# A change to a kernel

A Trainium2 kernel in raw Bass for eight cores. Each change is traced through the code before it is run; then its result is given, and at the end why.

## The inputs

From the reference program:

~~~python
kernel_name = 'mk_seq_preln_d1_jaxref_2048_e6fc28'
def setup_inputs(seed: int = 0):
    np.random.seed(seed)
    _w = jnp.asarray
    def _L0_attn_setup():
        import jax, jax.numpy as jnp
        import numpy as np
        H, KVH, DH = (16, 4, 128)
        EPS = 1e-08
        def _rmsnorm(t, gamma):
            ms = jnp.mean(t * t, axis=-1, keepdims=True)
            return t * jax.lax.rsqrt(ms + EPS) * gamma
        key = jax.random.key(seed)
        ks = jax.random.split(key, 5)
        d = H * DH
        kv_d = KVH * DH
        x = jax.random.normal(ks[0], (2, 2048, d), dtype=jnp.float32)
        Wq = jax.random.normal(ks[1], (d, d), dtype=jnp.float32) * d ** (-0.5)
        Wk = jax.random.normal(ks[2], (d, kv_d), dtype=jnp.float32) * d ** (-0.5)
        Wv = jax.random.normal(ks[3], (d, kv_d), dtype=jnp.float32) * d ** (-0.5)
        Wo = jax.random.normal(ks[4], (d, d), dtype=jnp.float32) * d ** (-0.5)
        q_gamma = jnp.ones((DH,), dtype=jnp.float32)
        k_gamma = jnp.ones((DH,), dtype=jnp.float32)
        return {'x': x, 'Wq': Wq, 'Wk': Wk, 'Wv': Wv, 'Wo': Wo, 'q_gamma': q_gamma, 'k_gamma': k_gamma}
    _L0_attn_in = _L0_attn_setup()
    def _L0_ffn_setup():
        import jax, jax.numpy as jnp
        import numpy as np
        B, S, H, I = (1, 64, 2048, 6144)
        def _quantized_matmul(x, w, scale):
            wq = w.astype(jnp.float8_e4m3fn).astype(x.dtype)
            y = jnp.einsum('bsi,io->bso', x, wq)
            return y * scale
        key = jax.random.key(seed)
        ks = jax.random.split(key, 7)
        return {'x': jax.random.normal(ks[0], (B, S, H), dtype=jnp.float32), 'gate_w': jax.random.normal(ks[1], (H, I), dtype=jnp.float32) * 0.02, 'up_w': jax.random.normal(ks[2], (H, I), dtype=jnp.float32) * 0.02, 'down_w': jax.random.normal(ks[3], (I, H), dtype=jnp.float32) * 0.02, 'gate_scale': jax.random.uniform(ks[4], (I,), dtype=jnp.float32, minval=0.5, maxval=1.5), 'up_scale': jax.random.uniform(ks[5], (I,), dtype=jnp.float32, minval=0.5, maxval=1.5), 'down_scale': jax.random.uniform(ks[6], (H,), dtype=jnp.float32, minval=0.5, maxval=1.5)}
    _L0_ffn_in = _L0_ffn_setup()
    _d = {
        "L0_attn_x": _L0_attn_in["x"],
        "L0_attn_Wq": _L0_attn_in["Wq"],
        "L0_attn_Wk": _L0_attn_in["Wk"],
        "L0_attn_Wv": _L0_attn_in["Wv"],
        "L0_attn_Wo": _L0_attn_in["Wo"],
        "L0_attn_q_gamma": _L0_attn_in["q_gamma"],
        "L0_attn_k_gamma": _L0_attn_in["k_gamma"],
        "L0_ffn_gate_w": _L0_ffn_in["gate_w"],
        "L0_ffn_up_w": _L0_ffn_in["up_w"],
        "L0_ffn_down_w": _L0_ffn_in["down_w"],
        "L0_ffn_gate_scale": _L0_ffn_in["gate_scale"],
        "L0_ffn_up_scale": _L0_ffn_in["up_scale"],
        "L0_ffn_down_scale": _L0_ffn_in["down_scale"],
    }
    _x0 = _d["L0_attn_x"]
    _d["L0_attn_x"] = jax.random.normal(jax.random.fold_in(jax.random.key(seed), 1), (4, 4096, 2048), dtype=_x0.dtype)
    del _x0
    return _d
~~~

## The kernel

This version passes the check below. Parts that the changes do not touch are left out, as marked.

~~~python
import numpy as np
import concourse.bass as bass
import concourse.mybir as mybir
from concourse.bass_utils import run_bass_kernel_spmd
F32 = mybir.dt.float32
BF16 = mybir.dt.bfloat16
FP8 = mybir.dt.float8e4
U8 = mybir.dt.uint8
AF = mybir.ActivationFunctionType
ALU = mybir.AluOpType
AX = mybir.AxisListType
D = 2048
DC = 16
S = 4096
NT = 8
KVH = 4
TOK = 2048
NSLOT = 32
II = 6144
NICG = 48
ICH = 24
KB = 1024
SB0 = 16512
SM_SCALE = 128.0 ** -0.5
C_OFF = 36.0
# ... lines 26 to 29 left out
def steps_before(g):
    qc, hg = divmod(g, 8)
# ... lines 32 to 95 left out
def sums_before(g):
    qc, hg = divmod(g, 8)
# ... lines 98 to 110 left out
def _build():
    nc = bass.Bass("TRN2", target_bir_lowering=False)
    x = nc.dram_tensor("x", [S, D], F32, kind="ExternalInput").ap()
    wq = nc.dram_tensor("wq", [D, D], F32, kind="ExternalInput").ap()
    wk = nc.dram_tensor("wk", [D, 512], F32, kind="ExternalInput").ap()
    wv = nc.dram_tensor("wv", [D, 512], F32, kind="ExternalInput").ap()
    wo = nc.dram_tensor("wo", [D, D], F32, kind="ExternalInput").ap()
    gw = nc.dram_tensor("gw", [D, II], F32, kind="ExternalInput").ap()
    uw = nc.dram_tensor("uw", [D, II], F32, kind="ExternalInput").ap()
    dw = nc.dram_tensor("dw", [II, D], F32, kind="ExternalInput").ap()
# ... lines 121 to 126 left out
    dsc = nc.dram_tensor("dsc", [1, D], F32, kind="ExternalInput").ap()
    idm = nc.dram_tensor("idm", [128, 128], F32, kind="ExternalInput").ap()
    msk = nc.dram_tensor("msk", [128, 512], F32, kind="ExternalInput").ap()
    out = nc.dram_tensor("out", [TOK, D], F32, kind="ExternalOutput").ap()
    x1d = nc.dram_tensor("x1d", [TOK, D], F32, kind="Internal").ap()
    wqd = nc.dram_tensor("wqd", [8, 128, DC * 256], BF16, kind="Internal").ap()
    wod = nc.dram_tensor("wod", [4, 2, 128, 8 * 512], BF16, kind="Internal").ap()
    xnd = nc.dram_tensor("xnd", [2, 128, DC * 512], BF16, kind="Internal").ap()
    def sb(name, cols, dt, at):
        return nc.alloc_sbuf_tensor_at(name, [128, cols], dt, offset=SB0 + at)
    semaphore = nc.alloc_semaphore
    khat = sb("khat", KVH * S, BF16, 0)
    vtok = sb("vtok", 32 * 512, BF16, 32 * KB)
    XT = [sb(f"xnT{i}", DC * 512, BF16, (64 + 16 * i) * KB) for i in range(3)]
    wqs = [sb(f"wqs{i}", DC * 256, BF16, (186 + 8 * i) * KB) for i in range(2)]
    small = 202 * KB
    ident = sb("ident", 128, BF16, small)
    ones = sb("ones", 128, BF16, small + 256)
    mask = sb("mask", 512, BF16, small + 512)
    gs_sb = sb("gs_sb", NICG, F32, small + 1536)
    us_sb = sb("us_sb", NICG, F32, small + 1728)
    mv = sb("mv", 64, F32, small + 1920)
    rstd = sb("rstd", 32, F32, small + 2176)
# ... lines 150 to 153 left out
    st2 = sb("st2", 16 * 24, F32, small + 2816)
    mv2 = sb("mv2", 32, F32, small + 4352)
    ln2 = sb("ln2", 16, F32, small + 4480)
    rstd2 = sb("rstd2", 16, F32, small + 4544)
    gq = sb("gq", 1, F32, small + 4672)
    gk = sb("gk", 1, F32, small + 4704)
    gg = sb("gg", 1, F32, small + 4736)
    biasC = sb("biasC", 1, F32, small + 4768)
    eps5 = sb("eps5", 1, F32, small + 4800)
    eps8 = sb("eps8", 1, F32, small + 4832)
    gmax = sb("gmax", 1, F32, small + 4864)
    psS = [nc.alloc_psum_tensor(f"psS{i}", [128, 1024], F32) for i in range(2)]
    psAV = nc.alloc_psum_tensor("psAV", [128, 1024], F32)
    psF = [nc.alloc_psum_tensor(f"psF{i}", [128, 512], F32) for i in range(2)]
    bank = [psS[0][:, 0:512], psS[0][:, 512:1024], psS[1][:, 0:512], psS[1][:, 512:1024],
            psAV[:, 0:512], psAV[:, 512:1024], psF[0][:, :], psF[1][:, :]]
    def blocks8(ap):
        return ap.rearrange("p (c f) -> p c f", c=8)
    def pair(ap):
        return ap.rearrange("p (h f) -> p h f", h=2)
    const_in = semaphore("const_in")
    cast_in = semaphore("cast_in")
    wq_in = [semaphore(f"wq_in{i}") for i in range(2)]
    wq4_in = [semaphore(f"wq4_in{i}") for i in range(2)]
    gu_in = [semaphore(f"gu_in{i}") for i in range(2)]
    x1_out = [semaphore(f"x1_out{i}") for i in range(3)]
    xs_out = [semaphore(f"xs_out{i}") for i in range(2)]
    wq23 = [sb(f"wq23_{i}", DC * 256, BF16, (112 + 8 * i) * KB) for i in range(2)]
    def wq_slice(g):
        return wq23[g - 2] if g in (2, 3) else wqs[g % 2]
# ... lines 184 to 199 stand in the diff
    d_gam = semaphore("d_gam")
# ... lines 201 to 216 stand in the diff
    def tile_of(u):
        return NT - 1 - u
# ... lines 219 to 248 stand in the diff
            pool.wait_ge(t_k, KVH * NT)
            for g in (2, 3):
                pool.dma_start(out=wq_slice(g)[:, :],
# ... lines 252 to 280 stand in the diff
                if c >= 2:
                    pe.wait_ge(a_kr, c - 1)
# ... lines 283 to 320 stand in the diff
            dve.memset(eps5[:, :], 1e-5)
            dve.memset(eps8[:, :], 1e-8).then_inc(d_const, 1)
            def stats(n):
                dve.wait_ge(x_in[n % 3], 16 * (n // 3 + 1))
                if n:
                    dve.wait_ge(d_stat, n)
                for j in range(4):
                    dve.bn_stats(bnp[:, 6 * j:6 * j + 6], xrow[n % 3][:, j * 512:(j + 1) * 512]).then_inc(d_bn, 1)
                r = 4 * tile_of(n // 4) + n % 4
                dve.wait_ge(d_bn, 4 * n + 4)
                dve.bn_aggr(mv[:, 2 * r:2 * r + 2], bnp[:, :]).then_inc(d_stat, 1)
# ... lines 332 to 350 stand in the diff
                t = tile_of(u)
                dve.scalar_tensor_tensor(khat[:, kvh * S + t * 512:kvh * S + (t + 1) * 512], KVB[kvh], gg[:, 0:1],
                                         krs[c % 2][:, :], ALU.mult, ALU.mult).then_inc(d_khat, 1)
            stats(0)
# ... lines 355 to 395 stand in the diff
        def _(act):
            def std(n):
                r = 4 * tile_of(n // 4) + n % 4
                act.wait_ge(d_stat, n + 1)
                if n == 0:
                    act.wait_ge(d_const, 1)
                act.activation(out=lnv[:, r:r + 1], in_=mv[:, 2 * r + 1:2 * r + 2], func=AF.Ln,
# ... lines 403 to 417 stand in the diff
                if c >= 2:
                    act.wait_ge(t_ks, c - 1)
                act.activation(out=ksq[c % 2][:, :], in_=KVB[kvh], func=AF.Square).then_inc(a_sq, 1)
            def key_std(u, kvh):
                c = KVH * u + kvh
                act.wait_ge(t_ks, c + 1)
                act.activation(out=KSB[c % 2], in_=KSB[c % 2], func=AF.Ln, bias=eps8[:, 0:1], scale=1.0 / 128).then_inc(a_kl, 1)
                act.wait_ge(a_kl, c + 1)
                if c >= 2:
                    act.wait_ge(d_khat, c - 1)
                act.activation(out=krs[c % 2][:, :], in_=KSB[c % 2], func=AF.Exp, scale=-0.5).then_inc(a_kr, 1)
            def value(u, j):
                kb = 4 * tile_of(u) + j
                act.wait_ge(t_v, 4 * u + j + 1)
                act.activation(out=vtok[:, kb * 512:(kb + 1) * 512], in_=KVB[j], func=AF.Copy).then_inc(a_v, 1)
# ... lines 433 to 439 stand in the diff
                square(u, 0)
                if ahead:
# ... lines 442 to 470 stand in the diff
    acc = [sb(f"acc{i}", 1024, BF16, (152 + 2 * i) * KB) for i in range(2)]
    av = sb("av", 1024, F32, 156 * KB)
    qraw = sb("qraw", 1024, F32, 160 * KB)
    qsq = sb("qsq", 1024, BF16, 164 * KB)
    qr = sb("qr", 1024, F32, 168 * KB)
    qh = [sb(f"qh{i}", 1024, BF16, at_kb * KB) for i, at_kb in enumerate((172, 174, 166))]
    rl = sb("rl", 1024, F32, 176 * KB)
    pc = [sb(f"pc{i}", 512, F32, (180 + 2 * i) * KB) for i in range(3)]
    yrow = [sb(f"yrow{i}", 1024, F32, (186 + 4 * i) * KB) for i in range(2)]
    yn = [sb(f"yn{i}", 1024, BF16, (194 + 2 * i) * KB) for i in range(4)]
    yT = [sb(f"yT{i}", DC * 512, BF16, at_kb * KB) for i, at_kb in enumerate((80, 96, 64, 144))]
    gbuf = [sb(f"gbuf{i}", DC * 256, U8, (160 + 8 * i) * KB) for i in range(2)]
    ubuf = [sb(f"ubuf{i}", DC * 256, U8, (164 + 8 * i) * KB) for i in range(2)]
    fuse_lo = sb("fuse_lo", 32 * 1024, BF16, 0)
    fuse_hi = sb("fuse_hi", 16 * 1024, BF16, 112 * KB)
    gact = [sb(f"gact{i}", 512, BF16, (198 + i) * KB) for i in range(2)]
    dbuf = [sb(f"dbuf{i}", 8 * 512, U8, (186 + 4 * i) * KB) for i in range(3)]
    dsB = sb("dsB", D, F32, 80 * KB)
    oc = [sb(f"oc{i}", 512, F32, (88 + 2 * i) * KB) for i in range(6)]
    ot = [sb(f"ot{i}", 512, F32, (100 + 2 * i) * KB) for i in range(4)]
    GB = bank[0:2]
    UB = bank[2:4]
    def fuse(i):
        return fuse_lo[:, i * 1024:(i + 1) * 1024] if i < 32 else fuse_hi[:, (i - 32) * 1024:(i - 31) * 1024]
    xr_in = [semaphore(f"xr_in{i}") for i in range(2)]
    wo_in = [semaphore(f"wo_in{i}") for i in range(2)]
    pc_in = [semaphore(f"pc_in{i}") for i in range(3)]
    yr_in = [semaphore(f"yr_in{i}") for i in range(2)]
    p_res = semaphore("p_res")
# ... lines 500 to 519 left out
    def piece(w):
        chunk, k = divmod(w, 16)
# ... lines 522 to 527 left out
    t_u = semaphore("t_u")
# ... lines 529 to 534 left out
    def out_at(y):
        hf, q = divmod(y, 32)
        fc, tb = divmod(q, 8)
        return 8 * hf + tb, fc
    with nc.Block() as blk:
        @blk.sync
        def _(sp):
            def store(w):
                ob, cb, p = piece(w)
                sp.wait_ge(d_fill, wo_no(w) + 1)
                sp.dma_start(out=x1d[ob * 128:(ob + 1) * 128, cb * 512:(cb + 1) * 512], in_=pc[p][:, :]).then_inc(x1_out[p], 16)
            for g in range(8):
                if g in (2, 3):
                    sp.wait_ge(wq4_in[g - 2], 16)
                    sp.dma_start(out=wqd[g], in_=wq_slice(g)[:, :]).then_inc(wq4_out, 16)
                else:
                    sp.wait_ge(wq_in[g % 2], 16 if g < 2 else 16 * (g // 2))
                    sp.dma_start(out=wqd[g], in_=wq_slice(g)[:, :]).then_inc(wq_out[g % 2], 16)
            for w in range(64):
                if w in (0, 16):
                    i = w // 16
                    sp.wait_ge(t_fill, q_no(8 * i + 7) + 2)
                    sp.wait_ge(xs_out[1 - i], 16)
                    sp.dma_start(out=XT[1 + i][:, :], in_=xnd[i]).then_inc(xr_in[i], 16)
                ob, cb, p = piece(w)
                if w >= 3:
                    sp.wait_ge(x1_out[p], 16 * (w // 3))
                    sp.wait_ge(d_bn2, w - 2)
                r = own_row(ob)
                sp.dma_start(out=pc[p][:, :], in_=x[r * 128:(r + 1) * 128, cb * 512:(cb + 1) * 512]).then_inc(pc_in[p], 16)
                if w < 16 and w % 4 == 1:
                    for h in range(2):
                        sp.wait_ge(wo_in[h], 16 * (w // 4 + 1))
                        sp.dma_start(out=wod[w // 4, h], in_=wos[h][:, :]).then_inc(wo_out[h], 16)
# ... lines 569 to 572 left out
            def final(y):
                ob, fc = out_at(y)
                sp.wait_ge(d_out, y + 1)
                sp.dma_start(out=out[ob * 128:(ob + 1) * 128, fc * 512:(fc + 1) * 512], in_=ot[y % 4][:, :]).then_inc(out_done[y % 4], 16)
            for p in range(3):
                sp.wait_ge(x1_out[p], 16 * ((63 - p) // 3 + 1))
            sp.wait_ge(t_u, 2 * NICG)
            sp.dma_start(out=dsB[:, :], in_=dsc.broadcast_to([128, D])).then_inc(ds_in, 16)
            for y in range(64):
                ob, fc = out_at(y)
                if y >= 6:
                    sp.wait_ge(d_out, y - 5)
                sp.dma_start(out=oc[y % 6][:, :], in_=x1d[ob * 128:(ob + 1) * 128, fc * 512:(fc + 1) * 512]).then_inc(oc_in[y % 6], 16)
# ... lines 586 to 589 left out
            for i in range(4):
                sp.wait_ge(out_done[i], 16 * 16)
        @blk.gpsimd
        def _(pool):
            def load_wq(g):
# ... lines 595 to 598 left out
                c = g % 8
                if g < 10:
                    pool.wait_ge(wq_out[g % 2], 16 * (g // 2 - 1))
                if g < 8:
                    pool.dma_start(out=wq_slice(g)[:, :],
                                   in_=wq[:, c * 256:(c + 1) * 256].rearrange("(dc p) f -> p dc f", p=128)).then_inc(wq_in[g % 2], 16)
                else:
                    if g == 8:
                        pool.wait_ge(wq4_out, 32)
                        pool.wait_ge(wq_out[0], 48)
                        pool.wait_ge(wq_out[1], 48)
                    pool.dma_start(out=wq_slice(g)[:, :], in_=wqd[c]).then_inc(wq_in[g % 2], 16)
            def load_wo(cb):
                if cb:
                    pool.wait_ge(t_fill, wo_no(4 * cb - 1) + 1)
                c = cb % 4
                for h in range(2):
                    if cb < 4:
                        if cb:
                            pool.wait_ge(wo_out[h], 16 * cb)
                        pool.dma_start(out=wos[h][:, :],
                                       in_=wo[h * 1024:(h + 1) * 1024, c * 512:(c + 1) * 512].rearrange("(hd p) f -> p hd f", p=128)
                                       ).then_inc(wo_in[h], 16)
                    else:
                        if cb == 4:
                            pool.wait_ge(wo_out[h], 64)
                        pool.dma_start(out=wos[h][:, :], in_=wod[c, h]).then_inc(wo_in[h], 16)
            def residual(w):
                ob, cb, p = piece(w)
                r = own_row(ob)
# ... lines 629 to 643 stand in the diff
                if sl < 3:
                    pool.wait_ge(t_fill, tp_no(31) + 1)
                else:
                    fc3, ic3 = divmod(sl - 3, 6)
                    if ic3 == 5:
                        pool.wait_ge(t_dn, 8 * fc3 + 8)
                    else:
                        pool.wait_ge(t_dws, 5 * fc3 + ic3 + 1)
                pool.dma_start(out=dbuf[sl % 3].bitcast(FP8)[:, :],
                               in_=dw[ic * 1024:(ic + 1) * 1024, fc * 512:(fc + 1) * 512].rearrange("(k p) f -> p k f", p=128)
                               ).then_inc(dw_in[sl % 3], 16)
            load_wo(0)
            load_wq(4)
            load_wq(5)
            for g in range(3, NSLOT):
                if g + 3 < NSLOT:
                    load_wq(g + 3)
                if g >= 8:
                    residual(2 * g - 16)
                    residual(2 * g - 15)
                    if g % 2:
                        load_wo((g - 7) // 2)
                if g == 30:
                    pool.wait_ge(d_qh, NSLOT)
                    pool.wait_ge(t_ring, score_entry(29, 31) + 1)
                    gate_up(0, 0)
            pool.wait_ge(t_ring, score_entry(31, 31) + 1)
            gate_up(0, 1)
            for hf in range(2):
                for ich in range(2, ICH):
                    if hf == 0 and ich < 18:
                        residual(46 + ich)
                        if ich in (5, 9, 13):
                            load_wo(12 + (ich - 1) // 4)
                    gate_up(hf, ich)
                    if ich >= ICH - 3:
# ... lines 680 to 687 stand in the diff
                qc = g // 8
                if g % 8 == 0 and qc >= 2:
                    pe.wait_ge(xr_in[qc - 2], 16)
                if g in (2, 3):
                    pe.wait_ge(wq4_in[g - 2], 16)
                elif g < 2:
                    pe.wait_ge(wq_in[g], 16)
                else:
                    pe.wait_ge(wq_in[g % 2], 16 * (g // 2))
                for hd in range(2):
                    f = q_no(g) + hd
                    if f >= 2:
                        pe.wait_ge(d_fill, f - 1)
                    for dc in range(DC):
                        mm = pe.matmul(psF[f % 2][:, :], wq_slice(g)[:, dc * 256 + hd * 128:dc * 256 + (hd + 1) * 128],
                                       XT[X_BUF[qc]][:, dc * 512:(dc + 1) * 512], start=dc == 0, stop=dc == DC - 1)
                        if dc == DC - 1:
                            mm.then_inc(t_fill, 1)
                        yield
            def output(w):
                chunk, k = divmod(w, 16)
                cb, tok = divmod(k, 4)
                f = wo_no(w)
                pe.wait_ge(d_fill, f - 1)
                if k == 0:
                    pe.wait_ge(d_at, 8 * (chunk + 1))
                for h in range(DC):
                    if h % 8 == 0:
                        pe.wait_ge(wo_in[h // 8], 16 * (4 * chunk + cb + 1))
                    mm = pe.matmul(psF[f % 2][:, :], at[chunk % 2][:, h * 512 + tok * 128:h * 512 + (tok + 1) * 128],
                                   wos[h // 8][:, (h % 8) * 512:(h % 8 + 1) * 512],
                                   start=h == 0, stop=h == DC - 1)
                    if h == DC - 1:
                        mm.then_inc(t_fill, 1)
                    yield
            def transposed(k):
# ... lines 724 to 727 left out
                for c in range(8):
                    mm = pe.transpose(psF[f % 2].bitcast(BF16)[:, c * 128:(c + 1) * 128], src[:, c * 128:(c + 1) * 128], ident[:, :])
                    if c == 7:
                        mm.then_inc(t_fill, 1)
# ... lines 732 to 746 left out
            def query_sums(g):
# ... lines 748 to 751 left out
                for hd in range(2):
                    mm = pe.matmul(psS[e % 2][:, hd * 512:(hd + 1) * 512], ones[:, :], qsq[:, hd * 512:(hd + 1) * 512],
                                   start=True, stop=True)
                mm.then_inc(t_ring, 1)
            def scores(g, s):
                qc, hg = divmod(g, 8)
# ... lines 758 to 763 left out
                for hd in range(2):
                    mm = pe.matmul(psS[e % 2][:, hd * 512 + c0:(hd + 1) * 512],
                                   khat[:, (hg // 2) * S + kb * 128:(hg // 2) * S + (kb + 1) * 128],
                                   qh[g % 3][:, hd * 512 + c0:(hd + 1) * 512], start=True, stop=True)
                mm.then_inc(t_ring, 1)
            def weigh(g, s):
                qc, hg = divmod(g, 8)
# ... lines 771 to 778 left out
                for hd in range(2):
                    mm = pe.matmul(psAV[:, hd * 512 + c0:(hd + 1) * 512],
                                   vtok[:, kb * 512 + (hg // 2) * 128:kb * 512 + (hg // 2 + 1) * 128],
                                   pr[n % 4][:, hd * 512 + c0:(hd + 1) * 512], start=s == 0, stop=s == k - 1)
                mm.then_inc(t_av, 1)
            def weight_sums(g):
# ... lines 785 to 788 left out
                for hd in range(2):
                    for b in range(nb):
                        mm = pe.matmul(psS[e % 2][:, hd * 512:(hd + 1) * 512], ones[:, :],
                                       acc[b][:, hd * 512:(hd + 1) * 512], start=b == 0, stop=b == nb - 1)
                mm.then_inc(t_ring, 1)
# ... lines 794 to 815 left out
            for hf in range(2):
                for ich in range(ICH):
                    w = ich % 2
                    pe.wait_ge(gu_in[w], 32 * (hf * (ICH // 2) + ich // 2 + 1))
                    if ich == 0:
                        if hf == 0:
# ... lines 822 to 826 left out
                    for sub in range(2):
                        for tc2 in range(2):
                            n = ((hf * ICH + ich) * 2 + sub) * 2 + tc2
                            if n >= 2:
                                pe.wait_ge(d_fuse, n - 1)
                            for dc in range(DC):
                                mm = pe.matmul(GB[n % 2],
                                               gbuf[w].bitcast(FP8)[:, dc * 256 + sub * 128:dc * 256 + (sub + 1) * 128],
                                               yT[2 * hf + tc2][:, dc * 512:(dc + 1) * 512],
                                               start=dc == 0, stop=dc == DC - 1)
                            mm.then_inc(t_g, 1)
                            for dc in range(DC):
                                mm = pe.matmul(UB[n % 2],
                                               ubuf[w].bitcast(FP8)[:, dc * 256 + sub * 128:dc * 256 + (sub + 1) * 128],
                                               yT[2 * hf + tc2][:, dc * 512:(dc + 1) * 512],
                                               start=dc == 0, stop=dc == DC - 1)
                            mm.then_inc(t_u, 1)
                        if hf == 0 and sub == 0 and ich < 16:
                            fill(output(48 + ich), 16)
                    if hf == 0:
                        for k in range(16, 32):
                            if tp_slice(k) == ich:
                                fill(transposed(k), 8)
                pe.wait_ge(d_fuse, 2 * NICG * (hf + 1))
                for fc in range(4):
                    for ic in range(6):
                        sl = 24 * hf + 6 * fc + ic
                        pe.wait_ge(dw_in[sl % 3], 16 * (sl // 3 + 1))
                        for tb in range(8):
                            y = 32 * hf + 8 * fc + tb
# ... lines 857 to 861 left out
                            for k in range(8):
                                i = 8 * ic + k
                                mm = pe.matmul(bank[tb], fuse(i)[:, tb * 128:(tb + 1) * 128],
                                               dbuf[sl % 3].bitcast(FP8)[:, k * 512:(k + 1) * 512],
                                               start=ic == 0 and k == 0, stop=ic == 5 and k == 7)
                            if ic == 5:
                                mm.then_inc(t_dn, 1)
                            elif tb == 7:
                                mm.then_inc(t_dws, 1)
        @blk.vector
        def _(dve):
# ... lines 873 to 880 left out
            def query_out(g, hd):
# ... lines 882 to 886 left out
                if hd:
# ... lines 888 to 890 left out
                    dve.tensor_tensor(qsq[:, :], qraw[:, :], qraw[:, :], ALU.mult).then_inc(d_qsq, 1)
            def query_hat(g):
# ... lines 893 to 895 left out
                dve.tensor_tensor(qh[g % 3][:, :], qraw[:, :], qr[:, :], ALU.mult).then_inc(d_qh, 1)
            def output_out(w):
# ... lines 898 to 901 left out
                dve.tensor_tensor(pc[p][:, :], psF[f % 2][:, :], pc[p][:, :], ALU.add).then_inc(d_fill, 1)
                dve.wait_ge(d_fill, f + 1)
                dve.bn_stats(st2[:, ob * 24 + cb * 6:ob * 24 + cb * 6 + 6], pc[p][:, :]).then_inc(d_bn2, 1)
            def masked(g, s):
# ... lines 906 to 908 left out
                dve.tensor_tensor(tile, tile, pair(mask[:, (s % 2) * 256:(s % 2 + 1) * 256]), ALU.mult).then_inc(d_mask, 1)
            def sum_up(g, s):
# ... lines 911 to 917 left out
                if s % 16 == 1:
                    if s == 1 and g:
                        dve.wait_ge(t_ring, sum_entry(g - 1) + 1)
                    dve.tensor_tensor(a, pair(pr[(n - 1) % 4][:, :])[:, :, c0:512], p, ALU.add).then_inc(d_sum, 1)
                else:
                    dve.wait_ge(d_sum, sum_no(g, s) - 1)
                    dve.tensor_tensor(a, a, p, ALU.add).then_inc(d_sum, 1)
# ... lines 925 to 929 left out
            def attend(g):
                qc, hg = divmod(g, 8)
# ... lines 932 to 938 left out
                dve.tensor_tensor(at[qc % 2][:, 2 * hg * 512:(2 * hg + 2) * 512], av[:, :], rl[:, :], ALU.mult).then_inc(d_at, 1)
# ... lines 940 to 942 left out
            def second_apply(k):
                b, h = divmod(k, 2)
# ... lines 945 to 949 left out
                dve.tensor_scalar(src[:, :], yrow[k % 2][:, :], mv2[:, 2 * b:2 * b + 1], rstd2[:, b:b + 1],
                                  ALU.subtract, ALU.mult).then_inc(d_apply2, 1)
            def transposed_out(k):
                b, h = divmod(k, 2)
                f = tp_no(k)
                dve.wait_ge(t_fill, f + 1)
                dst = yT[b // 4][:, :].rearrange("p (dc t) -> p dc t", dc=DC)
                dve.tensor_copy(dst[:, 8 * h:8 * h + 8, (b % 4) * 128:(b % 4 + 1) * 128],
                                blocks8(psF[f % 2].bitcast(BF16)[:, 0:1024])).then_inc(d_fill, 1)
# ... lines 959 to 991 left out
            for hf in range(2):
                for icg in range(NICG):
                    for tc2 in range(2):
                        n = (hf * NICG + icg) * 2 + tc2
                        dve.wait_ge(t_u, n + 1)
                        dve.wait_ge(a_silu, n + 1)
                        dve.scalar_tensor_tensor(fuse(icg)[:, tc2 * 512:(tc2 + 1) * 512],
                                                 UB[n % 2], us_sb[:, icg:icg + 1], gact[n % 2][:, :],
                                                 ALU.mult, ALU.mult).then_inc(d_fuse, 1)
                    ich = icg // 2
                    if hf == 0 and icg % 2 == 0:
                        if ich < 16:
                            output_out(48 + ich)
                        if ich == 15:
                            for b in range(12, 16):
                                second_mean(b, 64)
                        for k in range(16, 32):
                            if tp_slice(k) == ich:
                                second_apply(k)
                    elif hf == 0:
                        for k in range(16, 32):
                            if tp_slice(k) == ich:
                                transposed_out(k)
                for q in range(32):
                    y = 32 * hf + q
# ... lines 1017 to 1022 left out
                    dve.tensor_tensor(ot[y % 4][:, :], bank[q % 8], dsB[:, fc * 512:(fc + 1) * 512], ALU.mult).then_inc(d_mul, 1)
                    dve.wait_ge(d_mul, y + 1)
                    dve.wait_ge(oc_in[y % 6], 16 * (y // 6 + 1))
                    dve.tensor_tensor(ot[y % 4][:, :], ot[y % 4][:, :], oc[y % 6][:, :], ALU.add).then_inc(d_out, 1)
        @blk.scalar
        def _(act):
            def query_std(g):
                e = q_entry(g)
                act.wait_ge(t_ring, e + 1)
                act.activation(out=psS[e % 2][:, :], in_=psS[e % 2][:, :], func=AF.Ln,
# ... lines 1033 to 1036 left out
                act.activation(out=qr[:, :], in_=psS[e % 2][:, :], func=AF.Exp, scale=-0.5).then_inc(a_ring, 1)
            def weights(g, s):
# ... lines 1039 to 1044 left out
                act.activation(out=pair(pr[n % 4][:, :])[:, :, c0:512], in_=pair(psS[e % 2][:, :])[:, :, c0:512],
                               func=AF.Exp, bias=biasC[:, 0:1], scale=SM_SCALE).then_inc(a_ring, 1)
            def weight_inv(g):
                e = sum_entry(g)
                act.wait_ge(t_ring, e + 1)
                act.activation(out=psS[e % 2][:, :], in_=psS[e % 2][:, :], func=AF.Ln, scale=1.0).then_inc(a_log, 1)
# ... lines 1051 to 1053 left out
                act.activation(out=rl[:, :], in_=psS[e % 2][:, :], func=AF.Exp, scale=-1.0).then_inc(a_ring, 1)
# ... lines 1055 to 1061 left out
            def load_row(k):
                b, h = divmod(k, 2)
# ... lines 1064 to 1094 left out
            for hf in range(2):
                for icg in range(NICG):
                    for tc2 in range(2):
                        n = (hf * NICG + icg) * 2 + tc2
# ... lines 1099 to 1103 left out
                    if hf == 0 and icg == 32:
                        second_std(2)
                    if hf == 0 and icg % 2:
# ... lines 1107 to 1119 left out
def kernel(L0_attn_x, L0_attn_Wq, L0_attn_Wk, L0_attn_Wv, L0_attn_Wo,
# ... lines 1121 to 1125 left out
    shared = {
        "wq": f32(L0_attn_Wq), "wk": f32(L0_attn_Wk), "wv": f32(L0_attn_Wv), "wo": f32(L0_attn_Wo),
        "gw": f32(L0_ffn_gate_w), "uw": f32(L0_ffn_up_w), "dw": f32(L0_ffn_down_w),
# ... lines 1129 to 1132 left out
        "dsc": f32(L0_ffn_down_scale).reshape(1, D),
        "idm": np.eye(128, dtype=np.float32),
# ... lines 1135 to 1137 left out
    for c in range(8):
        b, p = c // 2, c % 2
        xb = x[b].reshape(32, 128, D)[_block_order(p)].reshape(S, D)
        in_maps.append({"x": np.ascontiguousarray(xb), "msk": _host_mask(p), **shared})
    res = run_bass_kernel_spmd(nc, in_maps, core_ids=list(range(8)))
    outp = np.empty((4, S, D), np.float32)
# ... lines 1144 to 1150 left out
~~~

## The check

Each version is built for the chip and then run in the instruction-level simulator with its race detector on. The run must end, and the outputs must be finite and agree with the reference within bounds. A version can fail by a data race, a semaphore race, a deadlock, NaN or inf, wrong values, a read of memory that it has not written, or a refusal by the build. The simulator fills memory that was never written with NaN and refuses most reads of bytes that still belong to an earlier tile. The race detector takes semaphore waits and drains, with what follows from them, as order. Queue order serves between TensorE's matmuls and transposes, except in the row-tile case below; on another engine it does not order a compute instruction's write after an earlier compute instruction's read, whatever the distance. It also counts as data races, when nothing orders them, two engines on one PSUM bank and 32-partition quadrant, reads included; two matmuls from different row tiles of one tiling mode into one bank and quadrant; and two Pool instructions in which different Q7 cores both read or both write the same 16 partitions, the cores being counted from each operand's start partition. A wait on an engine's compute instruction covers its earlier compute instructions. Most reads of SBUF or PSUM bytes last written under another tensor's name are refused, padding included.

## Change 1, to the kernel above

~~~diff
--- before.py
+++ after.py
@@ -184,16 +184,15 @@
     wk_sb = sb("wk_sb", DC * 512, BF16, 112 * KB)
     wv_sb = sb("wv_sb", DC * 512, BF16, 128 * KB)
     xrow = [sb(f"xrow{i}", D, F32, (144 + 8 * i) * KB) for i in range(3)]
-    xn = [sb(f"xn{i}", D, BF16, (168 + 4 * i) * KB) for i in range(2)]
+    xn = [sb(f"xn{i}", D, BF16, at_kb * KB) for i, at_kb in enumerate((168, 172, 182))]
     ksq = [sb(f"ksq{i}", 512, BF16, (176 + i) * KB) for i in range(2)]
     krs = [sb(f"krs{i}", 512, F32, (178 + 2 * i) * KB) for i in range(2)]
-    gqB = sb("gqB", 128, F32, 182 * KB)
-    gkB = sb("gkB", 128, F32, 182 * KB + 512)
-    tpA = psS[0].bitcast(BF16)[:, 0:1024]
-    tpB = psS[0].bitcast(BF16)[:, 1024:2048]
+    gqB = sb("gqB", 128, F32, 0)
+    gkB = sb("gkB", 128, F32, 512)
     KVB = bank[2:6]
     KSB = bank[6:8]
     x_in = [semaphore(f"x_in{i}") for i in range(3)]
+    xt_in = [semaphore(f"xt_in{i}") for i in range(4)]
     wk_in = [semaphore(f"wk_in{i}") for i in range(4)]
     wv_in = [semaphore(f"wv_in{i}") for i in range(4)]
     d_const = semaphore("d_const")
@@ -201,16 +200,13 @@
     d_bn = semaphore("d_bn")
     d_stat = semaphore("d_stat")
     d_apply = semaphore("d_apply")
-    d_evac = semaphore("d_evac")
     d_khat = semaphore("d_khat")
     a_ln = semaphore("a_ln")
     a_rstd = semaphore("a_rstd")
-    a_evac = semaphore("a_evac")
     a_sq = semaphore("a_sq")
     a_kl = semaphore("a_kl")
     a_kr = semaphore("a_kr")
     a_v = semaphore("a_v")
-    t_tp = semaphore("t_tp")
     t_k = semaphore("t_k")
     t_v = semaphore("t_v")
     t_ks = semaphore("t_ks")
@@ -219,30 +215,46 @@
     with nc.Block() as blk:
         @blk.sync
         def _(sp):
+            def load_x(n):
+                r = 4 * tile_of(n // 4) + n % 4
+                if n >= 3:
+                    sp.wait_ge(d_apply, n - 2)
+                sp.dma_start(out=xrow[n % 3][:, :], in_=x[r * 128:(r + 1) * 128, :]).then_inc(x_in[n % 3], 16)
+            def transpose(n):
+                u, i = divmod(n, 4)
+                sp.wait_ge(d_apply, n + 1)
+                if u >= 3:
+                    sp.wait_ge(t_v, 4 * (u - 2))
+                if u in (4, 6):
+                    sp.wait_ge(xs_out[0 if u == 4 else 1], 16)
+                dst = XT[u % 3][:, :].rearrange("p (dc t) -> p dc t", dc=DC)
+                sp.dma_start_transpose(out=dst[:, :, i * 128:(i + 1) * 128], in_=xn[n % 3][:, :]).then_inc(xt_in[i], 16)
+            for n in range(3):
+                load_x(n)
             for ap_out, ap_in in ((gq, qg), (gk, kg), (gs_sb, gs), (us_sb, us)):
                 sp.dma_start(out=ap_out[:, :], in_=ap_in).then_inc(const_in, 16)
             sp.dma_start(out=gqB[:, :], in_=qgr.broadcast_to([128, 128])).then_inc(const_in, 16)
             sp.dma_start(out=gkB[:, :], in_=kgr.broadcast_to([128, 128])).then_inc(const_in, 16)
             for n in range(4 * NT):
-                u, i = divmod(n, 4)
-                r = 4 * tile_of(u) + i
-                if n >= 3:
-                    sp.wait_ge(d_apply, n - 2)
-                sp.dma_start(out=xrow[n % 3][:, :], in_=x[r * 128:(r + 1) * 128, :]).then_inc(x_in[n % 3], 16)
-                if n in (12, 20):
-                    sp.wait_ge(d_evac, n - 4)
-                    sp.wait_ge(a_evac, n - 4)
-                    sp.dma_start(out=xnd[1 if n == 12 else 0], in_=XT[(n // 4 - 2) % 3][:, :]).then_inc(xs_out[n // 20], 16)
+                if n + 3 < 4 * NT:
+                    load_x(n + 3)
+                transpose(n)
+                if n in (9, 17):
+                    u = n // 8 * 2 - 1
+                    for i in range(4):
+                        sp.wait_ge(xt_in[i], 16 * (u + 1))
+                    sp.dma_start(out=xnd[1 if n == 9 else 0], in_=XT[u % 3][:, :]).then_inc(xs_out[n // 17], 16)
         @blk.gpsimd
         def _(pool):
-            pool.dma_start(out=ident[:, :], in_=idm).then_inc(cast_in, 16)
-            pool.dma_start(out=mask[:, :], in_=msk).then_inc(cast_in, 16)
             for j in range(4):
                 pool.dma_start(out=wk_sb[:, j * 2048:(j + 1) * 2048],
                                in_=wk[j * 512:(j + 1) * 512, :].rearrange("(dc p) f -> p dc f", p=128)).then_inc(wk_in[j], 16)
             for j in range(4):
                 pool.dma_start(out=wv_sb[:, j * 2048:(j + 1) * 2048],
                                in_=wv[j * 512:(j + 1) * 512, :].rearrange("(dc p) f -> p dc f", p=128)).then_inc(wv_in[j], 16)
+            pool.dma_start(out=ident[:, :], in_=idm).then_inc(cast_in, 16)
+            pool.dma_start(out=mask[:, :], in_=msk).then_inc(cast_in, 16)
+            pool.wait_ge(t_k, KVH)
             for g in range(2):
                 pool.dma_start(out=wq_slice(g)[:, :],
                                in_=wq[:, g * 256:(g + 1) * 256].rearrange("(dc p) f -> p dc f", p=128)).then_inc(wq_in[g], 16)
@@ -252,29 +264,19 @@
                                in_=wq[:, g * 256:(g + 1) * 256].rearrange("(dc p) f -> p dc f", p=128)).then_inc(wq4_in[g - 2], 16)
         @blk.tensor
         def _(pe):
-            def transposes(n):
-                pe.wait_ge(d_apply, n + 1)
-                if n == 0:
-                    pe.wait_ge(cast_in, 32)
-                else:
-                    pe.wait_ge(d_evac, n)
-                    pe.wait_ge(a_evac, n)
-                for dc in range(DC):
-                    dst = (tpA if dc < 8 else tpB)[:, (dc % 8) * 128:(dc % 8 + 1) * 128]
-                    mm = pe.transpose(dst, xn[n % 2][:, dc * 128:(dc + 1) * 128], ident[:, :])
-                mm.then_inc(t_tp, 1)
-            def keys(u, kvh):
-                if kvh == 0:
-                    pe.wait_ge(d_evac, 4 * (u + 1))
-                    pe.wait_ge(a_evac, 4 * (u + 1))
+            def tile_in(u):
+                for i in range(4):
+                    pe.wait_ge(xt_in[i], 16 * (u + 1))
+            def keys(u, kvh, dcs=range(DC)):
+                if kvh == 0 and dcs[0] == 0:
+                    tile_in(u)
                 if u:
                     pe.wait_ge(a_v, 4 * (u - 1) + kvh + 1)
-                for dc in range(DC):
-                    if u == 0 and kvh == 0 and dc % 4 == 0:
-                        pe.wait_ge(wk_in[dc // 4], 16)
+                for dc in dcs:
                     mm = pe.matmul(KVB[kvh], wk_sb[:, dc * 512 + kvh * 128:dc * 512 + (kvh + 1) * 128],
                                    XT[u % 3][:, dc * 512:(dc + 1) * 512], start=dc == 0, stop=dc == DC - 1)
-                mm.then_inc(t_k, 1)
+                if dc == DC - 1:
+                    mm.then_inc(t_k, 1)
             def key_sums(u, kvh):
                 c = KVH * u + kvh
                 pe.wait_ge(a_sq, c + 1)
@@ -283,38 +285,38 @@
                 if c == 0:
                     pe.wait_ge(d_const, 1)
                 pe.matmul(KSB[c % 2], ones[:, :], ksq[c % 2][:, :], start=True, stop=True).then_inc(t_ks, 1)
-            def values(u, j):
-                pe.wait_ge(d_khat, KVH * u + j + 1)
-                for dc in range(DC):
-                    if u == 0 and j == 0 and dc % 4 == 0:
-                        pe.wait_ge(wv_in[dc // 4], 16)
+            def values(u, j, dcs=range(DC)):
+                if dcs[0] == 0:
+                    pe.wait_ge(d_khat, KVH * u + j + 1)
+                for dc in dcs:
                     mm = pe.matmul(KVB[j], XT[u % 3][:, dc * 512 + j * 128:dc * 512 + (j + 1) * 128],
                                    wv_sb[:, dc * 512:(dc + 1) * 512], start=dc == 0, stop=dc == DC - 1)
-                mm.then_inc(t_v, 1)
-            for n in range(4):
-                transposes(n)
-            for u in range(NT):
-                ahead = u + 1 < NT
+                if dc == DC - 1:
+                    mm.then_inc(t_v, 1)
+            for part in range(4):
+                pe.wait_ge(wk_in[part], 16)
+                for kvh in range(KVH):
+                    keys(0, kvh, range(4 * part, 4 * part + 4))
+            key_sums(0, 0)
+            key_sums(0, 1)
+            for part in range(4):
+                pe.wait_ge(wv_in[part], 16)
+                for j in range(4):
+                    values(0, j, range(4 * part, 4 * part + 4))
+                    if part == 0 and j < 2:
+                        key_sums(0, j + 2)
+            for u in range(1, NT):
                 keys(u, 0)
                 keys(u, 1)
                 key_sums(u, 0)
-                if ahead:
-                    transposes(4 * u + 4)
                 keys(u, 2)
                 key_sums(u, 1)
-                if ahead:
-                    transposes(4 * u + 5)
                 keys(u, 3)
                 key_sums(u, 2)
-                if ahead:
-                    transposes(4 * u + 6)
                 values(u, 0)
                 key_sums(u, 3)
-                values(u, 1)
-                if ahead:
-                    transposes(4 * u + 7)
-                values(u, 2)
-                values(u, 3)
+                for j in range(1, 4):
+                    values(u, j)
         @blk.vector
         def _(dve):
             dve.memset(ones[:, :], 1.0)
@@ -332,19 +334,10 @@
             def apply(n):
                 r = 4 * tile_of(n // 4) + n % 4
                 dve.wait_ge(a_rstd, n + 1)
-                if n >= 2:
-                    dve.wait_ge(t_tp, n - 1)
-                dve.tensor_scalar(xn[n % 2][:, :], xrow[n % 3][:, :], mv[:, 2 * r:2 * r + 1], rstd[:, r:r + 1],
+                if n >= 3:
+                    dve.wait_ge(xt_in[(n - 3) % 4], 16 * ((n - 3) // 4 + 1))
+                dve.tensor_scalar(xn[n % 3][:, :], xrow[n % 3][:, :], mv[:, 2 * r:2 * r + 1], rstd[:, r:r + 1],
                                   ALU.subtract, ALU.mult).then_inc(d_apply, 1)
-            def evacuate(n):
-                u, i = divmod(n, 4)
-                dve.wait_ge(t_tp, n + 1)
-                if u >= 3:
-                    dve.wait_ge(t_v, 4 * (u - 2))
-                if u in (4, 6):
-                    dve.wait_ge(xs_out[0 if u == 4 else 1], 16)
-                dst = XT[u % 3][:, :].rearrange("p (dc t) -> p dc t", dc=DC)
-                dve.tensor_copy(dst[:, 0:8, i * 128:(i + 1) * 128], blocks8(tpA)).then_inc(d_evac, 1)
             def khat_of(u, kvh):
                 c = KVH * u + kvh
                 dve.wait_ge(a_kr, c + 1)
@@ -355,41 +348,22 @@
             for n in range(4):
                 apply(n)
                 stats(n + 1)
-                if n == 0:
-                    dve.wait_ge(const_in, 96)
-                    dve.tensor_tensor(gg[:, :], gq[:, :], gk[:, :], ALU.mult)
-                    dve.tensor_tensor(gqB[:, :], gqB[:, :], gkB[:, :], ALU.mult).then_inc(d_gam, 1)
-                    dve.wait_ge(d_gam, 1)
-                    dve.tensor_reduce(gmax[:, :], gqB[:, :], AX.X, ALU.max, apply_absolute_value=True).then_inc(d_gam, 1)
-                    dve.wait_ge(d_gam, 2)
-                    dve.tensor_scalar(biasC[:, :], gmax[:, :], -(128.0 ** 0.5), C_OFF, ALU.mult, ALU.add).then_inc(d_gam, 1)
-                    dve.wait_ge(d_gam, 3)
-                evacuate(n)
+            dve.wait_ge(const_in, 96)
+            dve.tensor_tensor(gg[:, :], gq[:, :], gk[:, :], ALU.mult)
+            dve.tensor_tensor(gqB[:, :], gqB[:, :], gkB[:, :], ALU.mult).then_inc(d_gam, 1)
+            dve.wait_ge(d_gam, 1)
+            dve.tensor_reduce(gmax[:, :], gqB[:, :], AX.X, ALU.max, apply_absolute_value=True).then_inc(d_gam, 1)
+            dve.wait_ge(d_gam, 2)
+            dve.tensor_scalar(biasC[:, :], gmax[:, :], -(128.0 ** 0.5), C_OFF, ALU.mult, ALU.add).then_inc(d_gam, 1)
+            dve.wait_ge(d_gam, 3)
             for u in range(NT):
-                n = 4 * u + 4
-                ahead = u + 1 < NT
-                if ahead:
-                    apply(n)
-                    stats(n + 1)
-                    evacuate(n)
-                khat_of(u, 0)
-                if ahead:
-                    apply(n + 1)
-                    stats(n + 2)
-                    evacuate(n + 1)
-                khat_of(u, 1)
-                if ahead:
-                    apply(n + 2)
-                    stats(n + 3)
-                    evacuate(n + 2)
-                khat_of(u, 2)
-                if ahead:
-                    apply(n + 3)
-                    if u + 2 < NT:
-                        stats(n + 4)
-                khat_of(u, 3)
-                if ahead:
-                    evacuate(n + 3)
+                for i in range(4):
+                    n = 4 * u + 4 + i
+                    if n < 4 * NT:
+                        apply(n)
+                    if n + 1 < 4 * NT:
+                        stats(n + 1)
+                    khat_of(u, i)
             dve.tensor_scalar(ra[:, :], rstd[:, :], 1.0, None, ALU.add)
             dve.tensor_tensor(rb[:, :], mv[:, :].rearrange("p (r two) -> p r two", two=2)[:, :, 0], rstd[:, :], ALU.mult)
         @blk.scalar
@@ -403,15 +377,6 @@
                                bias=eps5[:, 0:1], scale=1.0).then_inc(a_ln, 1)
                 act.wait_ge(a_ln, n + 1)
                 act.activation(out=rstd[:, r:r + 1], in_=lnv[:, r:r + 1], func=AF.Exp, scale=-0.5).then_inc(a_rstd, 1)
-            def evacuate(n):
-                u, i = divmod(n, 4)
-                act.wait_ge(t_tp, n + 1)
-                if u >= 3:
-                    act.wait_ge(t_v, 4 * (u - 2))
-                if u in (4, 6):
-                    act.wait_ge(xs_out[0 if u == 4 else 1], 16)
-                dst = XT[u % 3][:, :].rearrange("p (dc t) -> p dc t", dc=DC)
-                act.activation(out=dst[:, 8:16, i * 128:(i + 1) * 128], in_=blocks8(tpB), func=AF.Copy).then_inc(a_evac, 1)
             def square(u, kvh):
                 c = KVH * u + kvh
                 act.wait_ge(t_k, c + 1)
@@ -433,7 +398,6 @@
             std(0)
             for n in range(4):
                 std(n + 1)
-                evacuate(n)
             for u in range(NT):
                 n = 4 * u + 4
                 ahead = u + 1 < NT
@@ -442,29 +406,20 @@
                     std(n + 1)
                 square(u, 1)
                 key_std(u, 0)
-                if ahead:
-                    evacuate(n)
                 square(u, 2)
                 if ahead:
                     std(n + 2)
                 key_std(u, 1)
-                if ahead:
-                    evacuate(n + 1)
                 square(u, 3)
                 if ahead:
                     std(n + 3)
                 key_std(u, 2)
-                if ahead:
-                    evacuate(n + 2)
                 value(u, 0)
                 key_std(u, 3)
                 if u + 2 < NT:
                     std(n + 4)
-                value(u, 1)
-                if ahead:
-                    evacuate(n + 3)
-                value(u, 2)
-                value(u, 3)
+                for j in range(1, 4):
+                    value(u, j)
     at = [sb("at0", DC * 512, BF16, 64 * KB), sb("at1", DC * 512, BF16, 112 * KB)]
     wos = [sb(f"wos{i}", 8 * 512, BF16, (128 + 8 * i) * KB) for i in range(2)]
     pr = [sb(f"pr{i}", 1024, BF16, (144 + 2 * i) * KB) for i in range(4)]
@@ -629,15 +584,23 @@
                 pool.wait_ge(pc_in[p], 16 * (w // 3 + 1))
                 pool.tensor_scalar(pc[p][:, :], pc[p][:, :], ra[:, r:r + 1], rb[:, r:r + 1],
                                    ALU.mult, ALU.subtract).then_inc(p_res, 1)
-            def gate_up(hf, ich):
+            def gate(hf, ich):
                 c = hf * ICH + ich
                 if c >= 2:
                     pool.wait_ge(t_u, 4 * (c - 1))
-                cols = slice(ich * 256, (ich + 1) * 256)
                 pool.dma_start(out=gbuf[ich % 2].bitcast(FP8)[:, :],
-                               in_=gw[:, cols].rearrange("(dc p) f -> p dc f", p=128)).then_inc(gu_in[ich % 2], 16)
+                               in_=gw[:, ich * 256:(ich + 1) * 256].rearrange("(dc p) f -> p dc f", p=128)
+                               ).then_inc(gu_in[ich % 2], 16)
+            def up(hf, ich):
+                c = hf * ICH + ich
+                if c >= 2:
+                    pool.wait_ge(t_u, 4 * (c - 1))
                 pool.dma_start(out=ubuf[ich % 2].bitcast(FP8)[:, :],
-                               in_=uw[:, cols].rearrange("(dc p) f -> p dc f", p=128)).then_inc(gu_in[ich % 2], 16)
+                               in_=uw[:, ich * 256:(ich + 1) * 256].rearrange("(dc p) f -> p dc f", p=128)
+                               ).then_inc(gu_in[ich % 2], 16)
+            def gate_up(hf, ich):
+                gate(hf, ich)
+                up(hf, ich)
             def down(hf, n):
                 sl = 24 * hf + n
                 fc, ic = divmod(n, 6)
@@ -680,8 +643,10 @@
                         down(hf, ich - (ICH - 3))
                 for n in range(3, 24):
                     down(hf, n)
-                    if hf == 0 and n in (12, 16):
-                        gate_up(1, (n - 12) // 4)
+                    if hf == 0 and n in (8, 14):
+                        gate(1, (n - 8) // 6)
+                    if hf == 0 and n in (11, 17):
+                        up(1, (n - 11) // 6)
         @blk.tensor
         def _(pe):
             def query(g):
~~~

### Trace

**Step 1. The diff, hunk by hunk.**
- Tensors: `xn` gets a third buffer at 182 KB; `gqB`/`gkB` move to offsets 0 and 512; `tpA`/`tpB` go; `xt_in[0..3]` is new.
- Semaphores `d_evac`, `a_evac`, `t_tp` go.
- SP: `load_x`, `transpose` (DMA transpose of `xn[n % 3]` into `XT[u % 3]`), and the `xnd` stores at n = 9 and 17.
- Pool: `ident` and `mask` loads move after the weights; `wait_ge(t_k, KVH)` comes before the `wq` loads.
- PE: PE transposes go; `keys` and `values` take `dcs`; tile 0 runs in four parts over dc.
- DVE: `apply` waits on `xt_in`; `evacuate` goes; the gamma block follows the first four applies.
- ACT: `evacuate` goes; the rest keeps its order.
- Second block: `gate_up` splits into `gate` and `up`; the prefetches move to n = 8, 11, 14, 17.

**Step 2. Do the moved tensors overlap anything live?**
`xn[2]` is 2048 × 2 = 4096 bytes, 182 to 186 KB. `wqs[0]` starts at 186 KB, `krs[1]` ends at 182 KB. `gqB` and `gkB` occupy bytes 0 to 1023, which belong to `khat` tile t = 0, kvh = 0. `tile_of(u)` is 7 − u, so those bytes are written at u = 7. The last `gqB` read is the `tensor_reduce`, and `dve.wait_ge(d_gam, 2)` follows it on the same engine. Later reads of `khat` there follow a `khat` write. Clean.

**Step 3. Can `xt_in[i]` be met by the wrong transposes?**
Transposes n and n + 4 share `xt_in[n % 4]`. Transpose n + 4 waits `d_apply` ≥ n + 5, so apply(n + 4) has run, and apply(n + 3) before it. apply(n + 3) waited `xt_in[n % 4]` ≥ 16·(n//4 + 1), the full count of transpose n. Two on one semaphore are never in flight together. At n = 9, SP asks for 32 on each; transposes 0 to 7 give exactly that, and 8 and 9 start only after 4 and 5 have landed. The same wait orders rewriting `xn[n % 3]` after the transpose that reads it.

**Step 4. `XT` reuse and the `xnd` stores.**
At n = 9, u = 9//8·2 − 1 = 1, stored to `xnd[1]` with `xs_out[0]`; at n = 17, u = 3, `XT[0]` to `xnd[0]` with `xs_out[1]`. Tile 4 rewrites `XT[1]` after `xs_out[0]`, tile 6 rewrites `XT[0]` after `xs_out[1]`. For u ≥ 3, `t_v` ≥ 4(u − 2) means tile u − 3 is fully read, keys included, since PE issues them earlier. All transposes come from SP, so the Trainium skill's warning about two transposing streams does not apply. The operand is 2-byte, 128 partitions, with an SBUF destination on an HWDGE queue: inside the skill's stated limits.

**Step 5. Tile 0 keys on PE.**
Part 0 waits `wk_in[0]`, then `keys(0, 0..3, 0..3)`; only kvh = 0 calls `tile_in(0)`. Four accumulation groups are open at once, in `KVB = bank[2:6]`, one bank each. The skill's rule on `first_mm` concerns groups sharing a bank and quadrant, so none clears another. Part 3 raises `t_k` to 1, 2, 3, 4. Then `key_sums(0, 0)` and `key_sums(0, 1)` run, needing `a_sq` 1 and 2.

**Step 6. Tile 0 values on PE against ACT and DVE.**
PE order after that:
- part 0, j = 0: wait `d_khat` ≥ 1; then `key_sums(0, 2)`, which needs `a_sq` 3 and `a_kr` ≥ 1.
- part 0, j = 1: wait `d_khat` ≥ 2; then `key_sums(0, 3)`, which needs `a_sq` 4 and `a_kr` ≥ 2.
- part 0, j = 2: wait `d_khat` ≥ 3.
- part 0, j = 3: wait `d_khat` ≥ 4.
- parts 1 and 2: no increment.
- part 3, j = 0: `if dc == DC - 1: mm.then_inc(t_v, 1)`, the first increment of `t_v`.

So `t_v` reaches 1 only after `d_khat` has reached 4. Does ACT allow that? Its u = 0 order is square 0, square 1, key_std 0, square 2, key_std 1, square 3, key_std 2, then `value(u, 0)`, then `key_std(u, 3)`, with `std` calls between.

Running it: square 0 and 1 raise `a_sq` to 2; PE gives `t_ks` 1 and 2; key_std 0 gives `a_kr` 1; DVE `khat_of(0, 0)` gives `d_khat` 1. Square 2 waits `t_ks` ≥ 1, `a_sq` is 3; key_std 1 gives `a_kr` 2, `d_khat` 2. PE passes j = 0, `key_sums(0, 2)`, j = 1 and, once square 3 has run, `key_sums(0, 3)`, so `t_ks` is 4. key_std 2 (c = 2, `d_khat` ≥ 1) gives `a_kr` 3, and `d_khat` becomes 3. PE runs j = 2 of part 0.

Now PE is at `pe.wait_ge(d_khat, KVH * u + j + 1)` with value 4. ACT is at `value(0, 0)`: `act.wait_ge(t_v, 4 * u + j + 1)` with value 1, while `t_v` is 0. DVE's `khat_of(0, 3)` holds `dve.wait_ge(a_kr, c + 1)` with value 4, and `a_kr` is 3.

**Step 7. Does anything break the cycle?**
`a_kr` 4 comes only from `key_std(0, 3)`, behind `value(0, 0)` in ACT's queue; the skill calls ACT's queue strict FIFO. `d_khat` 4 comes only from `khat_of(0, 3)`. `t_v` comes only from the last dc of `values`, in part 3. PE matmuls keep program order. The cycle is PE on `d_khat` 4, DVE on `a_kr` 4, ACT on `t_v` 1, and it does not depend on timing. In the earlier code `values(u, 0)` ran all 16 dc before the later `values` waits, so `t_v` 1 came after `d_khat` 1. For u ≥ 1 the new code still does that; only tile 0 is affected.

**Step 8. Do DVE, SP and the `std` chain reach that point without an earlier stop?**
In the u = 0 loop DVE runs apply(4), stats(5), khat 0 and so on to apply(7), stats(8), khat 3. stats(8) needs `load_x(8)`, issued by SP at n = 5 after `d_apply` ≥ 6. SP's first `t_v` wait comes at n = 12. `std(n + 3)` = `std(7)` precedes `value(0, 0)`, so apply(7) has its `a_rstd` ≥ 8. The run does arrive at the cycle.

**Step 9. Remaining places.**
Pool waits `t_k` ≥ 4 before the `wq` loads; that is met, and its later `t_k` 32 is not. PE no longer waits `cast_in` ≥ 32 before `ident` is used; the uses of `ident` and `mask` lie in the second block, whose guarding lines are left out, so nothing is claimed. The split `gate`/`up` keeps two increments of 16 per chunk against `32 * (...)`, and the `t_u` wait guards both buffers. At n = 8 and 11 of hf = 0, chunk 24 needs `t_u` ≥ 92 of the 96 given: closed.

**Step 10. Weighing.**
The certain fault is the three-engine cycle on tile 0, early in the run and on every schedule. A refusal of the new SBUF-to-SBUF transpose by the builder would come earlier, but nothing printed supports it; a missing `cast_in` order would come later. The forecast is that the run stops in the first block with PE, DVE and ACT waiting on each other.

Verdict before the run: it deadlocks (chance of passing: 4 in 100).

### Result

The version deadlocked.

~~~text
DeadlockException: Deadlock detected!
simulate(): machine quiescent with 5 timeline(s) still parked — deadlock:
  Core 0: PE waits for DVE, DVE waits for ACT, ACT waits for PE.
  Core 0: PE is stuck at I-379 (EventSemaphore, just before kernel.py:292): d_khat (Sem133) is 3 and must be >= 4. DVE I-1611 (TensorScalarPtr, kernel.py:345) would add 1, but comes 1 instruction after I-1610, where DVE is stuck; 28 more instructions would add to it.
  Core 0: DVE is stuck at I-1610 (EventSemaphore, just before kernel.py:345): a_kr (Sem138) is 3 and must be >= 4. ACT I-1990 (Activation, kernel.py:393) would add 1, but comes 6 instructions after I-1984, where ACT is stuck; 28 more instructions would add to it.
  Core 0: ACT is stuck at I-1984 (EventSemaphore, just before kernel.py:397): t_v (Sem141) is 0 and must be >= 1. PE I-422 (Matmult, kernel.py:292) would add 1, but comes 43 instructions after I-379, where PE is stuck; 31 more instructions would add to it.
  Core 0: PL is stuck at I-275 (EventSemaphore, just before kernel.py:263): t_k (Sem140) is 4 and must be >= 32. PE I-455 (Matmult, kernel.py:276) would add 1, but comes 76 instructions after I-379, where PE is stuck; 27 more instructions would add to it.
  Core 0: SP is stuck at I-132 (EventSemaphore, just before kernel.py:222): d_apply (Sem132) is 8 and must be >= 9. DVE I-1614 (TensorScalarPtr, kernel.py:339) would add 1, but comes 4 instructions after I-1610, where DVE is stuck; 23 more instructions would add to it.
~~~

## Trying a fix

Steps 6 and 7 found this: `d_khat` 3 of 4, `a_kr` 3 of 4, `t_v` 0 of 1; Pool and SP are followers. The repair needs `key_std(u, 3)` ahead of `value(u, 0)`, keeping the four-part values. The `cast_in` wait the change dropped returns after tile 0.

~~~diff
--- before.py
+++ after.py
@@ -306,4 +306,5 @@
                     if part == 0 and j < 2:
                         key_sums(0, j + 2)
+            pe.wait_ge(cast_in, 32)
             for u in range(1, NT):
                 keys(u, 0)
@@ -415,6 +416,6 @@
                     std(n + 3)
                 key_std(u, 2)
+                key_std(u, 3)
                 value(u, 0)
-                key_std(u, 3)
                 if u + 2 < NT:
                     std(n + 4)
~~~

`key_std(0, 3)` needs only `t_ks` 4 and `d_khat` 2, both reached before part 0 stops at j = 3, so `a_kr` 4 and `d_khat` 4 follow. For later tiles, `key_sums(u, 3)` waits for no `value` of that tile. Pool issues both `cast_in` loads before its `t_k` wait, so the restored wait closes no cycle. The main risk is the layout or ordering of the new DMA transposes, which the deadlock left unchecked; it looks modest. Chance of passing: 82 in 100.

The patched version passed the check.

The run confirms the ACT swap: tile 0 closes and the outputs agree; the patched version was not run on a chip. The swap cures the deadlock and keeps the four-part `values`. It places `value(u, 0)` behind `key_sums(u, 3)` on every tile, where only tile 0 needs it. The `cast_in` hunk guesses that left-out lines do not guard `ident` and `mask`.

## Why change 1 failed

The rule, from the code: an engine's queue runs in order, so a wait at its head also holds the increments queued behind it, and a cycle of such waits closes on every schedule. The same ACT order passed before because `values(u, 0)` ran all 16 dc after needing only the first `khat_of` of its tile, and raised `t_v` before the later waits.

A chip would hang too: the waits are ordinary semaphores, and the Trainium skill's page on hangs names an unsatisfiable set of waits (not run).

The trace in hindsight. The forecast of the trace was right. Step 6 decided it, with step 7 showing that nothing breaks the cycle; step 9's Pool wait on `t_k` 32 also shows in the message. Step 9 left open the `cast_in` order before `ident` and `mask` are used, because the guarding lines are left out. The patched version restores that wait, so its pass does not tell whether it was needed. Step 10's doubt over a refused SBUF-to-SBUF transpose is settled for the build and the simulator: the failing version was built and ran as far as the cycle, and the patched version ran to the end with correct outputs.

To carry over. When a matmul loop is split so that several groups advance together, find where each group's completion increment now falls, and check every engine that waits on the first one for work, queued behind that wait, that the later groups' entry waits need.
